# A change to a kernel

A Trainium2 kernel in Tile for eight cores. Each change is traced through the code before it is run; then its result is given, and at the end why.

## The inputs

From the reference program:

~~~python
kernel_name = 'mk_flamingo_gated_d1_seqx_r8_bae4a1'
~~~

The reference program's inputs, by name, type and shape, before any split over the cores:

~~~text
x: bfloat16 [8, 128, 256]
ctx_2048: bfloat16 [8, 128, 256]
g_xattn: bfloat16 [1]
g_ffn: bfloat16 [1]
L0_xattn_ssm_kernel: bfloat16 [16, 256]
L0_xattn_D: bfloat16 [16]
L0_ffn_w_gate: bfloat16 [1024, 256]
L0_ffn_w_up: bfloat16 [1024, 256]
L0_ffn_w_down: bfloat16 [256, 1024]
~~~

## The kernel

This version passes the check below.

~~~python
import concourse.bass as bass
from concourse import mybir
from concourse.libnrt import PhysicalAddress, get_dma_mask_from_physical
from concourse.masks import make_identity
from concourse.replica_groups import logical_to_physical_core_id
BF = mybir.dt.bfloat16
F16 = mybir.dt.float16
F32 = mybir.dt.float32
U16 = mybir.dt.uint16
ALU = mybir.AluOpType
ACT = mybir.ActivationFunctionType
AX = mybir.AxisListType
WOFF = 130.0
AOFF = 1536.0
EPS = 1e-5
def input_shard_spec():
    ax = ("core_a", "core_b", "hbm")
    return {
        "x": (None, ax, None),
        "ctx_2048": (None, ax, None),
        "L0_xattn_ssm_kernel": (ax, None),
        "L0_xattn_D": (ax,),
    }
def kernel(tc, ins, outs):
    with tc.sbuf_pool(name="sb", bufs=1) as sb, \
            tc.psum_pool(name="psA", bufs=4) as psA, \
            tc.psum_pool(name="psT", bufs=2) as psT, \
            tc.psum_pool(name="psB", bufs=1) as psB:
        with tc.manual_schedule():
            y, every, col, cc = body(tc, ins, sb, psA, psT, psB)
        finish(tc, outs[0], y, every, col, cc)
def body(tc, ins, sb, psA, psT, psB):
    nc = tc.nc
    V, S, G, T = nc.vector, nc.scalar, nc.gpsimd, nc.tensor
    def st(shape, dt, name):
        return sb.tile(shape, dt, name=name)
    kp = st([1, 2, 384], BF, "kp")
    xr = st([128, 256], BF, "xr")
    kr = st([128, 256], BF, "kr")
    gg = st([128, 4], BF, "gg")
    M = st([128, 2, 256], BF, "M")
    wT = [st([128, 2, 1024], BF, "wgT"), st([128, 2, 1024], BF, "wuT"), st([128, 8, 256], BF, "wdT")]
    wnames = ["L0_ffn_w_gate", "L0_ffn_w_up", "L0_ffn_w_down"]
    ident = st([128, 128], BF, "ident")
    G.dma_start(out=xr[:], in_=ins["x"][:, :, :].rearrange("b m l -> m b l"))
    make_identity(nc, ident[:])
    G.dma_start(out=gg[:, 0:1], in_=ins["g_xattn"][:].partition_broadcast(128))
    def load_w(k, hf):
        nc.sync.dma_start_transpose(out=wT[k][:, :, hf * 512:(hf + 1) * 512],
                                    in_=ins[wnames[k]][hf * 512:(hf + 1) * 512, :])
    V.memset(kp[:, :, 0:128], 0.0)
    nc.sync.dma_start(out=kp[0:1, :, 128:384], in_=ins["L0_xattn_ssm_kernel"][:, :].unsqueeze(0))
    nc.sync.dma_start(out=kr[:], in_=ins["ctx_2048"][:, :, :].rearrange("b m l -> m b l"))
    nc.sync.dma_start(out=gg[:, 2:4], in_=ins["L0_xattn_D"][:].partition_broadcast(128))
    load_w(0, 0)
    load_w(0, 1)
    load_w(1, 0)
    load_w(1, 1)
    nc.sync.dma_start_transpose(out=wT[2][:], in_=ins[wnames[2]][:, :])
    identh = st([128, 128], F16, "identh")
    ones = st([128, 128], F32, "ones")
    cst = st([128, 5], F32, "cst")
    onec = st([128, 1], BF, "onec")
    negc = st([128, 1], BF, "negc")
    tg = st([128, 2], F32, "tg")
    wu_ = st([128, 1], F32, "wu_")
    dsc = st([128, 2], F32, "dsc")
    C = st([128, 2, 257], BF, "C")
    Dd = st([128, 2, 128], BF, "Dd")
    wsrc = st([128, 512], BF, "wsrc")
    V.memset(cst[:, 0:1], -0.5)
    V.memset(cst[:, 1:2], -WOFF)
    V.memset(cst[:, 2:3], -AOFF)
    V.memset(cst[:, 3:4], AOFF)
    V.memset(cst[:, 4:5], WOFF)
    S.activation(wu_[:], cst[:, 0:1], ACT.Sigmoid)
    kap = kp[:, :, :]
    for h in range(2):
        (S, G)[h].dma_start(out=M[:, h, :], in_=bass.AP(
            kap.tensor, kap.offset + 128 + 384 * h, [list(kap.ap[0]), [-1, 128], [1, 256]]))
    V.memset(wsrc[:], 0.0)
    V.memset(negc[:], -WOFF)
    V.memset(onec[:], 1.0)
    V.memset(ones[:], 1.0 / 262144.0)
    V.memset(C[:], -1.0 / 256.0)
    V.memset(C[:, :, 256:257], 1.0 / 256.0)
    misc = psB.tile([128, 512], F32, name="misc")
    def warm(n, cols=128):
        for _ in range(n):
            T.matmul(misc[:, 512 - cols:512], lhsT=wsrc[:, 0:128], rhs=wsrc[:, 0:cols], start=True, stop=True)
    warm(9, 256)
    s6 = st([128, V.BN_STATS_DIM], F32, "s6")
    mv1 = st([128, V.BN_AGGR_DIM], F32, "mv1")
    rs1 = st([128, 1], F32, "rs1")
    rt1 = st([128, 1], F32, "rt1")
    kT = st([128, 2, 128], BF, "kT")
    xTr = st([128, 2, 128], BF, "xTr")
    qT = st([128, 2, 128], BF, "qT")
    qn = st([128, 256], BF, "qn")
    kv = st([128, 2, 2, 8, 8, 8], BF, "kv")
    S.copy(dsc[:], gg[:, 2:4])
    for lb in range(2):
        V.tensor_tensor(out=C[:, lb, lb * 128:(lb + 1) * 128], in0=C[:, lb, lb * 128:(lb + 1) * 128], in1=ident[:], op=ALU.add)
    V.tensor_copy(identh[:], ident[:])
    V.bn_stats(s6[:], xr[:])
    kTp = psT.tile([128, 2, 128], BF, name="tp", tag="tp")
    for s in range(2):
        T.transpose(kTp[:, s, :], kr[:, s * 128:(s + 1) * 128], ident[:])
    xTp = psT.tile([128, 2, 128], BF, name="tp", tag="tp")
    for s in range(2):
        T.transpose(xTp[:, s, :], xr[:, s * 128:(s + 1) * 128], ident[:])
    V.bn_aggr(mv1[:], s6[:])
    for hh in range(2):
        V.tensor_scalar(out=Dd[:, hh, :], in0=ident[:], scalar1=dsc[:, hh:hh + 1], scalar2=None, op0=ALU.mult)
    S.copy(kT[:], kTp[:])
    S.copy(xTr[:], xTp[:])
    S.activation(tg[:, 0:1], gg[:, 0:1], ACT.Tanh)
    G.tensor_scalar(out=rs1[:], in0=mv1[:, 1:2], scalar1=1.0, scalar2=EPS, op0=ALU.mult, op1=ALU.add)
    G.tensor_tensor(out=rs1[:], in0=rs1[:], in1=cst[:, 0:1], op=ALU.pow)
    G.tensor_tensor(out=rt1[:], in0=rs1[:], in1=tg[:, 0:1], op=ALU.mult)
    warm(6)
    def mk_kv(E, s, h):
        a = kT[:, s, h * 64:(h + 1) * 64].rearrange("p (i b) -> p i b", i=8)
        E.tensor_tensor(
            out=kv[:, s, h], in0=a.unsqueeze(2).to_broadcast([128, 8, 8, 8]),
            in1=a.unsqueeze(1).to_broadcast([128, 8, 8, 8]), op=ALU.mult)
    x1 = psB.tile([128, 257], F32, name="x1")
    mk_kv(V, 0, 0)
    for s in range(2):
        T.matmul(x1[:], lhsT=xTr[:, s, :], rhs=C[:, s, :], start=(s == 0), stop=False)
    mk_kv(V, 0, 1)
    V.tensor_scalar(out=qn[:], in0=xr[:], scalar1=mv1[:, 0:1], scalar2=rt1[:], op0=ALU.subtract, op1=ALU.mult)
    mk_kv(V, 1, 0)
    mk_kv(G, 1, 1)
    G.dma_start(out=gg[:, 1:2], in_=ins["g_ffn"][:].partition_broadcast(128))
    every = st([128, 8, 256], BF, "every")
    P = st([128, 2, 8, 2, 64], BF, "P")
    Y = {}
    for lb, h in ((0, 0), (0, 1), (1, 0), (1, 1)):
        Y[lb, h] = psA.tile([128, 8, 8, 8], F32, name="Y", tag="Y")
    for h in range(2):
        T.matmul(Y[0, h][:], lhsT=Dd[:, h, :], rhs=kv[:, 0, h], start=True, stop=False)
    qTp = psT.tile([128, 2, 128], BF, name="tp", tag="tp")
    warm(2)
    for s in range(2):
        T.transpose(qTp[:, s, :], qn[:, s * 128:(s + 1) * 128], ident[:])
    for h in range(2):
        T.matmul(Y[0, h][:], lhsT=M[:, h, 0:128], rhs=kv[:, 0, h], start=False, stop=True)
    part = st([128, 6], F32, "part")
    junk = st([128, 2048], BF, "junk")
    junk2 = st([128, 256], BF, "junk2")
    wq = [st([128, 2, 1024], BF, "wgq"), st([128, 2, 1024], BF, "wuq"), st([128, 8, 256], BF, "wdq")]
    ws = [st([128, 1], F32, f"ws{k}") for k in range(3)]
    wi = [st([128, 1], F32, f"wi{k}") for k in range(3)]
    wv = [st([128, 2048], BF, f"wv{k}") for k in range(3)]
    wa = st([128, 1024], BF, "wa")
    wflat = [wT[k][:].rearrange("p a b -> p (a b)") for k in range(3)]
    qflat = [wq[k][:].rearrange("p a b -> p (a b)") for k in range(3)]
    def absum(k, hf):
        if k < 2:
            a = wT[k][:, :, hf * 512:(hf + 1) * 512]
        else:
            a = wT[k][:, hf * 4:(hf + 1) * 4, :]
        o = junk[:, hf * 1024:(hf + 1) * 1024].rearrange("p (a b) -> p a b", a=a.shape[1])
        S.activation(o, a, ACT.Abs, accum_out=part[:, 2 * k + hf:2 * k + hf + 1])
    def tot_mm(k):
        T.matmul(misc[:, 2 * k:2 * k + 2], lhsT=ones[:], rhs=part[:, 2 * k:2 * k + 2], start=True, stop=True)
    def tot_scale(k):
        V.tensor_scalar(out=ws[k][:], in0=misc[:, 2 * k:2 * k + 1], scalar1=misc[:, 2 * k + 1:2 * k + 2], scalar2=EPS,
                        op0=ALU.add, op1=ALU.add)
    def tot_recip(k):
        V.reciprocal(wi[k][:], ws[k][:])
    def round_(k, E=None, lo=0, hi=2048):
        (E or V).tensor_scalar(out=wv[k][:, lo:hi], in0=wflat[k][:, lo:hi], scalar1=wi[k][:], scalar2=WOFF, op0=ALU.mult, op1=ALU.add)
    def clip_(k, c=None, n=None):
        o, i = wq[k][:], wv[k][:].rearrange("p (a b) -> p a b", a=2)
        if c is not None:
            o, i = o[:, c, :], i[:, c, :]
        else:
            o, i = o[:, :, n * 512:(n + 1) * 512], i[:, :, n * 512:(n + 1) * 512]
        V.tensor_scalar(out=o, in0=i, scalar1=WOFF - 1, scalar2=WOFF + 1, op0=ALU.max, op1=ALU.min)
    def qmult(lb, h, i0=0, i1=8, src=None):
        q = qT[:, lb, h * 64:(h + 1) * 64].rearrange("p (i b) -> p i b", i=8)[:, i0:i1]
        V.tensor_tensor(out=P[:, lb, i0:i1, h, :].rearrange("p i (j b) -> p i j b", j=8),
                        in0=(src if src is not None else Y[lb, h])[:, i0:i1],
                        in1=q.unsqueeze(2).to_broadcast([128, i1 - i0, 8, 8]), op=ALU.mult)
    def x1_mm(lb, i0=0, i1=8, last=False):
        for i in range(i0, i1):
            T.matmul(x1[:], lhsT=P[:, lb, i].rearrange("p h x -> p (h x)"), rhs=C[:, lb, :],
                     start=False, stop=(last and i == i1 - 1))
    absum(0, 0)
    V.tensor_copy(qT[:], qTp[:])
    qmult(0, 0)
    for h in range(2):
        T.matmul(Y[1, h][:], lhsT=Dd[:, h, :], rhs=kv[:, 1, h], start=True, stop=False)
        T.matmul(Y[1, h][:], lhsT=M[:, h, 128:256], rhs=kv[:, 0, h], start=False, stop=False)
        T.matmul(Y[1, h][:], lhsT=M[:, h, 0:128], rhs=kv[:, 1, h], start=False, stop=True)
    absum(0, 1)
    qmult(0, 1)
    tot_mm(0)
    x1_mm(0)
    qmult(1, 0)
    absum(1, 0)
    tot_scale(0)
    qmult(1, 1, 0, 4)
    tot_recip(0)
    round_(0, G, 0, 1024)
    x1_mm(1, 0, 4)
    qmult(1, 1, 4, 8)
    round_(0, G, 1024, 2048)
    x1_mm(1, 4, 8, last=True)
    absum(1, 1)
    rs2 = st([128, 1], F32, "rs2")
    ssq = st([128, 1], F32, "ssq")
    mean = st([128, 1], F32, "mean")
    x1s = st([128, 256], F32, "x1s")
    am = st([128, 1], F32, "am")
    am2 = st([128, 1], F32, "am2")
    a2 = st([128, 1], F32, "a2")
    sx = st([128, 1], F32, "sx")
    xq = st([128, 256], F16, "xq")
    xT = st([128, 2, 128], BF, "xT")
    V.tensor_reduce(out=am[:], in_=x1[:, 0:256], axis=AX.X, op=ALU.max, apply_absolute_value=True)
    V.tensor_scalar(out=am2[:], in0=am[:], scalar1=EPS ** 1.5, scalar2=1.0 / 127.0, op0=ALU.max, op1=ALU.mult)
    V.reciprocal(a2[:], am2[:])
    S.activation(junk2[:], x1[:, 0:256], ACT.Square, accum_out=ssq[:])
    V.tensor_scalar(out=xq[:], in0=x1[:, 0:256], scalar1=a2[:], scalar2=AOFF, op0=ALU.mult, op1=ALU.add)
    clip_(0, c=0)
    warm(14)
    tot_mm(1)
    tot_scale(1)
    xqp = psT.tile([128, 2, 128], F16, name="tp", tag="tp")
    for s in range(2):
        T.transpose(xqp[:, s, :], xq[:, s * 128:(s + 1) * 128], identh[:])
    S.activation(xT[:], xqp[:], ACT.Identity, bias=cst[:, 2:3])
    warm(5)
    clip_(0, c=1)
    tot_recip(1)
    G.tensor_scalar(out=rs2[:], in0=ssq[:], scalar1=1.0 / 256.0, scalar2=EPS, op0=ALU.mult, op1=ALU.add)
    G.tensor_tensor(out=rs2[:], in0=rs2[:], in1=cst[:, 0:1], op=ALU.pow)
    round_(1)
    absum(2, 0)
    fg = st([128, 1], F32, "fg")
    fu = st([128, 1], F32, "fu")
    fi = st([128, 1], F32, "fi")
    cu = st([128, 1], F32, "cu")
    bg = st([128, 1], F32, "bg")
    G.tensor_tensor(out=sx[:], in0=am2[:], in1=rs2[:], op=ALU.mult)
    G.tensor_tensor(out=fg[:], in0=sx[:], in1=ws[0][:], op=ALU.mult)
    for c in range(2):
        T.matmul(misc[:, 8:9], lhsT=xT[:, c, :], rhs=negc[:], start=(c == 0), stop=(c == 1))
    S.activation(bg[:], misc[:, 8:9], ACT.Identity, scale=fg[:])
    S.copy(cu[:], misc[:, 8:9])
    G.tensor_tensor(out=fu[:], in0=sx[:], in1=ws[1][:], op=ALU.mult)
    h = st([128, 2, 512], F32, "h")
    sig = st([128, 2, 512], F32, "sig")
    gps, ups = [], []
    def ffn_mm(k, n, lst):
        p = psA.tile([128, 512], F32, name="Y", tag="Y")
        for c in range(2):
            T.matmul(p[:], lhsT=xT[:, c, :], rhs=wq[k][:, c, n * 512:(n + 1) * 512], start=(c == 0), stop=(c == 1))
        lst.append(p)
    ffn_mm(0, 0, gps)
    ffn_mm(0, 1, gps)
    S.activation(sig[:, 0, :], gps[0][:], ACT.Sigmoid, bias=bg[:], scale=fg[:])
    clip_(1, n=0)
    clip_(1, n=1)
    S.activation(sig[:, 1, :], gps[1][:], ACT.Sigmoid, bias=bg[:], scale=fg[:])
    ffn_mm(1, 0, ups)
    V.tensor_scalar(out=wa[:].bitcast(U16), in0=wflat[2][:, 1024:2048].bitcast(U16), scalar1=0x7FFF, scalar2=None, op0=ALU.bitwise_and)
    for k in range(8):
        T.matmul(misc[:, 6:7], lhsT=wa[:, k * 128:(k + 1) * 128], rhs=onec[:], start=(k == 0), stop=(k == 7))
    S.copy(part[:, 5:6], misc[:, 6:7])
    ffn_mm(1, 1, ups)
    tot_mm(2)
    hm = st([128, 2], F32, "hm")
    hA = st([128, 1], F32, "hA")
    hs = st([128, 1], F32, "hs")
    ah = st([128, 1], F32, "ah")
    fl = st([128, 1], F32, "fl")
    V.reciprocal(fi[:], fu[:])
    for n in range(2):
        V.scalar_tensor_tensor(out=h[:, n, :], in0=ups[n][:], scalar=cu[:], in1=sig[:, n, :], op0=ALU.add, op1=ALU.mult)
        V.tensor_reduce(out=hm[:, n:n + 1], in_=h[:, n, :], axis=AX.X, op=ALU.max, apply_absolute_value=True)
        if n == 0:
            tot_scale(2)
            V.tensor_scalar(out=fl[:], in0=fi[:], scalar1=EPS, scalar2=hm[:, 0:1], op0=ALU.mult, op1=ALU.max)
            tot_recip(2)
            V.tensor_scalar(out=hA[:], in0=fl[:], scalar1=1.0 / 127.0, scalar2=None, op0=ALU.mult)
            round_(2, G, 0, 1024)
            S.activation(wv[2][:, 1024:2048], wflat[2][:, 1024:2048], ACT.Identity, scale=wi[2][:], bias=cst[:, 4:5])
    S.activation(tg[:, 1:2], gg[:, 1:2], ACT.Tanh)
    S.copy(mean[:], x1[:, 256:257])
    S.activation(x1s[:], x1[:, 0:256], ACT.Identity, bias=mean[:])
    V.scalar_tensor_tensor(out=hs[:], in0=hm[:, 1:2], scalar=1.0 / 127.0, in1=hA[:], op0=ALU.mult, op1=ALU.max)
    V.reciprocal(ah[:], hs[:])
    for hf in range(2):
        S.activation(qflat[2][:, hf * 1024:(hf + 1) * 1024], wv[2][:, hf * 1024:(hf + 1) * 1024], ACT.Sign, bias=cst[:, 1:2])
    col = tc.collective(replica_groups=[list(range(8))], shared_outs=[every[:]], sems=1)
    cc = col.__enter__()
    c1 = st([128, 1], F32, "c1")
    c2 = st([128, 1], F32, "c2")
    c3 = st([128, 1], F32, "c3")
    G.tensor_tensor(out=c1[:], in0=fu[:], in1=ws[2][:], op=ALU.mult)
    G.tensor_tensor(out=c2[:], in0=c1[:], in1=tg[:, 1:2], op=ALU.mult)
    G.tensor_tensor(out=c3[:], in0=c2[:], in1=hs[:], op=ALU.mult)
    hq = st([128, 8, 128], F16, "hq")
    hT = st([128, 8, 128], BF, "hT")
    dn = psB.tile([128, 257], F32, name="x1")[:, 0:256]
    V.tensor_scalar(out=hq[:, 0:4, :].rearrange("p a b -> p (a b)"), in0=h[:, 0, :], scalar1=ah[:], scalar2=AOFF,
                    op0=ALU.mult, op1=ALU.add)
    V.tensor_scalar(out=hq[:, 4:8, :].rearrange("p a b -> p (a b)"), in0=h[:, 1, :], scalar1=ah[:], scalar2=AOFF,
                    op0=ALU.mult, op1=ALU.add)
    warm(30)
    for n in range(2):
        hp = psT.tile([128, 4, 128], F16, name="tp", tag="tp")
        for k in range(4):
            T.transpose(hp[:, k, :], hq[:, n * 4 + k, :], identh[:])
        V.tensor_scalar(out=hT[:, n * 4:(n + 1) * 4, :], in0=hp[:], scalar1=AOFF, scalar2=None, op0=ALU.subtract)
    for c in range(8):
        T.matmul(dn, lhsT=hT[:, c, :], rhs=wq[2][:, c, :], start=(c == 0), stop=(c == 7))
    y = st([128, 256], BF, "y")[:]
    V.scalar_tensor_tensor(out=y, in0=dn, scalar=c3[:], in1=x1s[:], op0=ALU.mult, op1=ALU.add)
    return y, every, col, cc
def finish(tc, out, y, every, col, cc):
    nc = tc.nc
    ov = out[:, :, :].rearrange("b (r m) l -> m b r l", r=8)
    (recv,) = cc.sems
    for arm in tc.SwitchCoreId([mybir.EngineType.Pool, mybir.EngineType.SP], n=128):
        me = arm.logical % 8
        cores = [PhysicalAddress.from_phys(logical_to_physical_core_id(arm.logical - me + r, 0), node_id=0)
                 for r in range(8)]
        masks = [get_dma_mask_from_physical(p.phys, cores[0].phys) for p in cores]
        cc.remote_dma(every[:, me, :], y, remote_sem=recv, pid=cores[0].pnc, routing_id=cores[0].rid,
                      dma_engine_mask=masks[me])
        if me == 0:
            cc.wait_inc(recv, sum(bin(m).count("1") for m in masks), acquire=[every[:]])
            nc.sync.dma_start(out=ov, in_=every[:])
    col.__exit__(None, None, None)
~~~

## The check

Each version is built for the chip and then run in the instruction-level simulator with its race detector on. The run must end, and the outputs must be finite and agree with the reference within bounds. A version can fail by a data race, a semaphore race, a deadlock, NaN or inf, wrong values, a read of memory that it has not written, or a refusal by the build. The simulator fills memory that was never written with NaN and refuses most reads of bytes that still belong to an earlier tile. Tile gives a tile its slot at its first write; tiles of one tag take their slots in the order in which the code first writes them, while other ready work may be reordered; a deadlock over slots is found when the kernel is built.

## Change 1, to the kernel above

~~~diff
--- before.py
+++ after.py
@@ -42,16 +42,16 @@
     wT = [st([128, 2, 1024], BF, "wgT"), st([128, 2, 1024], BF, "wuT"), st([128, 8, 256], BF, "wdT")]
     wnames = ["L0_ffn_w_gate", "L0_ffn_w_up", "L0_ffn_w_down"]
     ident = st([128, 128], BF, "ident")
-    G.dma_start(out=xr[:], in_=ins["x"][:, :, :].rearrange("b m l -> m b l"))
+    G.dma_start(out=kr[:], in_=ins["ctx_2048"][:, :, :].rearrange("b m l -> m b l"))
     make_identity(nc, ident[:])
-    G.dma_start(out=gg[:, 0:1], in_=ins["g_xattn"][:].partition_broadcast(128))
+    G.dma_start(out=gg[:, 2:4], in_=ins["L0_xattn_D"][:].partition_broadcast(128))
     def load_w(k, hf):
         nc.sync.dma_start_transpose(out=wT[k][:, :, hf * 512:(hf + 1) * 512],
                                     in_=ins[wnames[k]][hf * 512:(hf + 1) * 512, :])
     V.memset(kp[:, :, 0:128], 0.0)
+    nc.sync.dma_start(out=xr[:], in_=ins["x"][:, :, :].rearrange("b m l -> m b l"))
     nc.sync.dma_start(out=kp[0:1, :, 128:384], in_=ins["L0_xattn_ssm_kernel"][:, :].unsqueeze(0))
-    nc.sync.dma_start(out=kr[:], in_=ins["ctx_2048"][:, :, :].rearrange("b m l -> m b l"))
-    nc.sync.dma_start(out=gg[:, 2:4], in_=ins["L0_xattn_D"][:].partition_broadcast(128))
+    nc.sync.dma_start(out=gg[:, 0:1], in_=ins["g_xattn"][:].partition_broadcast(128))
     load_w(0, 0)
     load_w(0, 1)
     load_w(1, 0)
@@ -88,7 +88,7 @@
     def warm(n, cols=128):
         for _ in range(n):
             T.matmul(misc[:, 512 - cols:512], lhsT=wsrc[:, 0:128], rhs=wsrc[:, 0:cols], start=True, stop=True)
-    warm(9, 256)
+    warm(6, 256)
     s6 = st([128, V.BN_STATS_DIM], F32, "s6")
     mv1 = st([128, V.BN_AGGR_DIM], F32, "mv1")
     rs1 = st([128, 1], F32, "rs1")
@@ -98,27 +98,28 @@
     qT = st([128, 2, 128], BF, "qT")
     qn = st([128, 256], BF, "qn")
     kv = st([128, 2, 2, 8, 8, 8], BF, "kv")
-    S.copy(dsc[:], gg[:, 2:4])
     for lb in range(2):
         V.tensor_tensor(out=C[:, lb, lb * 128:(lb + 1) * 128], in0=C[:, lb, lb * 128:(lb + 1) * 128], in1=ident[:], op=ALU.add)
     V.tensor_copy(identh[:], ident[:])
     V.bn_stats(s6[:], xr[:])
+    xTp = psT.tile([128, 2, 128], BF, name="tp", tag="tp")
+    for s in range(2):
+        T.transpose(xTp[:, s, :], xr[:, s * 128:(s + 1) * 128], ident[:])
+    warm(2)
     kTp = psT.tile([128, 2, 128], BF, name="tp", tag="tp")
     for s in range(2):
         T.transpose(kTp[:, s, :], kr[:, s * 128:(s + 1) * 128], ident[:])
-    xTp = psT.tile([128, 2, 128], BF, name="tp", tag="tp")
-    for s in range(2):
-        T.transpose(xTp[:, s, :], xr[:, s * 128:(s + 1) * 128], ident[:])
     V.bn_aggr(mv1[:], s6[:])
+    V.tensor_copy(xTr[:], xTp[:])
+    S.copy(kT[:], kTp[:])
+    S.activation(tg[:, 0:1], gg[:, 0:1], ACT.Tanh)
+    S.copy(dsc[:], gg[:, 2:4])
     for hh in range(2):
-        V.tensor_scalar(out=Dd[:, hh, :], in0=ident[:], scalar1=dsc[:, hh:hh + 1], scalar2=None, op0=ALU.mult)
-    S.copy(kT[:], kTp[:])
-    S.copy(xTr[:], xTp[:])
-    S.activation(tg[:, 0:1], gg[:, 0:1], ACT.Tanh)
+        S.activation(Dd[:, hh, :], ident[:], ACT.Copy, scale=dsc[:, hh:hh + 1])
     G.tensor_scalar(out=rs1[:], in0=mv1[:, 1:2], scalar1=1.0, scalar2=EPS, op0=ALU.mult, op1=ALU.add)
     G.tensor_tensor(out=rs1[:], in0=rs1[:], in1=cst[:, 0:1], op=ALU.pow)
     G.tensor_tensor(out=rt1[:], in0=rs1[:], in1=tg[:, 0:1], op=ALU.mult)
-    warm(6)
+    warm(4)
     def mk_kv(E, s, h):
         a = kT[:, s, h * 64:(h + 1) * 64].rearrange("p (i b) -> p i b", i=8)
         E.tensor_tensor(
@@ -128,9 +129,8 @@
     mk_kv(V, 0, 0)
     for s in range(2):
         T.matmul(x1[:], lhsT=xTr[:, s, :], rhs=C[:, s, :], start=(s == 0), stop=False)
+    V.tensor_scalar(out=qn[:], in0=xr[:], scalar1=mv1[:, 0:1], scalar2=rt1[:], op0=ALU.subtract, op1=ALU.mult)
     mk_kv(V, 0, 1)
-    V.tensor_scalar(out=qn[:], in0=xr[:], scalar1=mv1[:, 0:1], scalar2=rt1[:], op0=ALU.subtract, op1=ALU.mult)
-    mk_kv(V, 1, 0)
     mk_kv(G, 1, 1)
     G.dma_start(out=gg[:, 1:2], in_=ins["g_ffn"][:].partition_broadcast(128))
     every = st([128, 8, 256], BF, "every")
@@ -138,14 +138,19 @@
     Y = {}
     for lb, h in ((0, 0), (0, 1), (1, 0), (1, 1)):
         Y[lb, h] = psA.tile([128, 8, 8, 8], F32, name="Y", tag="Y")
-    for h in range(2):
-        T.matmul(Y[0, h][:], lhsT=Dd[:, h, :], rhs=kv[:, 0, h], start=True, stop=False)
     qTp = psT.tile([128, 2, 128], BF, name="tp", tag="tp")
-    warm(2)
+    warm(6)
     for s in range(2):
         T.transpose(qTp[:, s, :], qn[:, s * 128:(s + 1) * 128], ident[:])
-    for h in range(2):
-        T.matmul(Y[0, h][:], lhsT=M[:, h, 0:128], rhs=kv[:, 0, h], start=False, stop=True)
+    def y_mm(lb, h):
+        T.matmul(Y[lb, h][:], lhsT=Dd[:, h, :], rhs=kv[:, lb, h], start=True, stop=False)
+        if lb:
+            T.matmul(Y[1, h][:], lhsT=M[:, h, 128:256], rhs=kv[:, 0, h], start=False, stop=False)
+        T.matmul(Y[lb, h][:], lhsT=M[:, h, 0:128], rhs=kv[:, lb, h], start=False, stop=True)
+    y_mm(0, 0)
+    y_mm(0, 1)
+    y_mm(1, 0)
+    y_mm(1, 1)
     part = st([128, 6], F32, "part")
     junk = st([128, 2048], BF, "junk")
     junk2 = st([128, 256], BF, "junk2")
@@ -172,13 +177,13 @@
         V.reciprocal(wi[k][:], ws[k][:])
     def round_(k, E=None, lo=0, hi=2048):
         (E or V).tensor_scalar(out=wv[k][:, lo:hi], in0=wflat[k][:, lo:hi], scalar1=wi[k][:], scalar2=WOFF, op0=ALU.mult, op1=ALU.add)
-    def clip_(k, c=None, n=None):
+    def clip_(k, E=None, c=None, n=None):
         o, i = wq[k][:], wv[k][:].rearrange("p (a b) -> p a b", a=2)
         if c is not None:
             o, i = o[:, c, :], i[:, c, :]
         else:
             o, i = o[:, :, n * 512:(n + 1) * 512], i[:, :, n * 512:(n + 1) * 512]
-        V.tensor_scalar(out=o, in0=i, scalar1=WOFF - 1, scalar2=WOFF + 1, op0=ALU.max, op1=ALU.min)
+        (E or V).tensor_scalar(out=o, in0=i, scalar1=WOFF - 1, scalar2=WOFF + 1, op0=ALU.max, op1=ALU.min)
     def qmult(lb, h, i0=0, i1=8, src=None):
         q = qT[:, lb, h * 64:(h + 1) * 64].rearrange("p (i b) -> p i b", i=8)[:, i0:i1]
         V.tensor_tensor(out=P[:, lb, i0:i1, h, :].rearrange("p i (j b) -> p i j b", j=8),
@@ -190,25 +195,25 @@
                      start=False, stop=(last and i == i1 - 1))
     absum(0, 0)
     V.tensor_copy(qT[:], qTp[:])
+    mk_kv(V, 1, 0)
     qmult(0, 0)
-    for h in range(2):
-        T.matmul(Y[1, h][:], lhsT=Dd[:, h, :], rhs=kv[:, 1, h], start=True, stop=False)
-        T.matmul(Y[1, h][:], lhsT=M[:, h, 128:256], rhs=kv[:, 0, h], start=False, stop=False)
-        T.matmul(Y[1, h][:], lhsT=M[:, h, 0:128], rhs=kv[:, 1, h], start=False, stop=True)
     absum(0, 1)
     qmult(0, 1)
     tot_mm(0)
     x1_mm(0)
-    qmult(1, 0)
+    qmult(1, 0, 0, 5)
     absum(1, 0)
     tot_scale(0)
-    qmult(1, 1, 0, 4)
+    qmult(1, 1, 0, 5)
     tot_recip(0)
     round_(0, G, 0, 1024)
-    x1_mm(1, 0, 4)
-    qmult(1, 1, 4, 8)
-    round_(0, G, 1024, 2048)
-    x1_mm(1, 4, 8, last=True)
+    x1_mm(1, 0, 5)
+    qmult(1, 0, 5, 8)
+    qmult(1, 1, 5, 8)
+    round_(0, V, 1024, 2048)
+    clip_(0, c=1)
+    clip_(0, G, c=0)
+    x1_mm(1, 5, 8, last=True)
     absum(1, 1)
     rs2 = st([128, 1], F32, "rs2")
     ssq = st([128, 1], F32, "ssq")
@@ -224,22 +229,24 @@
     V.tensor_scalar(out=am2[:], in0=am[:], scalar1=EPS ** 1.5, scalar2=1.0 / 127.0, op0=ALU.max, op1=ALU.mult)
     V.reciprocal(a2[:], am2[:])
     S.activation(junk2[:], x1[:, 0:256], ACT.Square, accum_out=ssq[:])
+    absum(2, 0)
     V.tensor_scalar(out=xq[:], in0=x1[:, 0:256], scalar1=a2[:], scalar2=AOFF, op0=ALU.mult, op1=ALU.add)
-    clip_(0, c=0)
-    warm(14)
+    tot_scale(1)
+    V.tensor_scalar(out=wa[:].bitcast(U16), in0=wflat[2][:, 1024:2048].bitcast(U16), scalar1=0x7FFF, scalar2=None, op0=ALU.bitwise_and)
     tot_mm(1)
-    tot_scale(1)
+    warm(16)
     xqp = psT.tile([128, 2, 128], F16, name="tp", tag="tp")
     for s in range(2):
         T.transpose(xqp[:, s, :], xq[:, s * 128:(s + 1) * 128], identh[:])
-    S.activation(xT[:], xqp[:], ACT.Identity, bias=cst[:, 2:3])
-    warm(5)
-    clip_(0, c=1)
+    for k in range(8):
+        T.matmul(misc[:, 6:7], lhsT=wa[:, k * 128:(k + 1) * 128], rhs=onec[:], start=(k == 0), stop=(k == 7))
     tot_recip(1)
+    V.tensor_scalar(out=xT[:], in0=xqp[:], scalar1=AOFF, scalar2=None, op0=ALU.subtract)
+    warm(2)
+    S.copy(part[:, 5:6], misc[:, 6:7])
     G.tensor_scalar(out=rs2[:], in0=ssq[:], scalar1=1.0 / 256.0, scalar2=EPS, op0=ALU.mult, op1=ALU.add)
     G.tensor_tensor(out=rs2[:], in0=rs2[:], in1=cst[:, 0:1], op=ALU.pow)
     round_(1)
-    absum(2, 0)
     fg = st([128, 1], F32, "fg")
     fu = st([128, 1], F32, "fu")
     fi = st([128, 1], F32, "fi")
@@ -267,32 +274,26 @@
     clip_(1, n=1)
     S.activation(sig[:, 1, :], gps[1][:], ACT.Sigmoid, bias=bg[:], scale=fg[:])
     ffn_mm(1, 0, ups)
-    V.tensor_scalar(out=wa[:].bitcast(U16), in0=wflat[2][:, 1024:2048].bitcast(U16), scalar1=0x7FFF, scalar2=None, op0=ALU.bitwise_and)
-    for k in range(8):
-        T.matmul(misc[:, 6:7], lhsT=wa[:, k * 128:(k + 1) * 128], rhs=onec[:], start=(k == 0), stop=(k == 7))
-    S.copy(part[:, 5:6], misc[:, 6:7])
+    tot_mm(2)
     ffn_mm(1, 1, ups)
-    tot_mm(2)
+    S.activation(tg[:, 1:2], gg[:, 1:2], ACT.Tanh)
+    S.copy(mean[:], x1[:, 256:257])
+    S.activation(x1s[:], x1[:, 0:256], ACT.Identity, bias=mean[:])
     hm = st([128, 2], F32, "hm")
-    hA = st([128, 1], F32, "hA")
     hs = st([128, 1], F32, "hs")
     ah = st([128, 1], F32, "ah")
     fl = st([128, 1], F32, "fl")
     V.reciprocal(fi[:], fu[:])
+    G.tensor_scalar(out=fl[:], in0=fi[:], scalar1=EPS, scalar2=1.0, op0=ALU.mult, op1=ALU.mult)
     for n in range(2):
         V.scalar_tensor_tensor(out=h[:, n, :], in0=ups[n][:], scalar=cu[:], in1=sig[:, n, :], op0=ALU.add, op1=ALU.mult)
-        V.tensor_reduce(out=hm[:, n:n + 1], in_=h[:, n, :], axis=AX.X, op=ALU.max, apply_absolute_value=True)
         if n == 0:
             tot_scale(2)
-            V.tensor_scalar(out=fl[:], in0=fi[:], scalar1=EPS, scalar2=hm[:, 0:1], op0=ALU.mult, op1=ALU.max)
-            tot_recip(2)
-            V.tensor_scalar(out=hA[:], in0=fl[:], scalar1=1.0 / 127.0, scalar2=None, op0=ALU.mult)
-            round_(2, G, 0, 1024)
-            S.activation(wv[2][:, 1024:2048], wflat[2][:, 1024:2048], ACT.Identity, scale=wi[2][:], bias=cst[:, 4:5])
-    S.activation(tg[:, 1:2], gg[:, 1:2], ACT.Tanh)
-    S.copy(mean[:], x1[:, 256:257])
-    S.activation(x1s[:], x1[:, 0:256], ACT.Identity, bias=mean[:])
-    V.scalar_tensor_tensor(out=hs[:], in0=hm[:, 1:2], scalar=1.0 / 127.0, in1=hA[:], op0=ALU.mult, op1=ALU.max)
+    tot_recip(2)
+    round_(2, G, 0, 1024)
+    S.activation(wv[2][:, 1024:2048], wflat[2][:, 1024:2048], ACT.Identity, scale=wi[2][:], bias=cst[:, 4:5])
+    V.tensor_reduce(out=hm[:, 0:1], in_=h[:].rearrange("p a b -> p (a b)"), axis=AX.X, op=ALU.max, apply_absolute_value=True)
+    V.tensor_scalar(out=hs[:], in0=hm[:, 0:1], scalar1=fl[:], scalar2=1.0 / 127.0, op0=ALU.max, op1=ALU.mult)
     V.reciprocal(ah[:], hs[:])
     for hf in range(2):
         S.activation(qflat[2][:, hf * 1024:(hf + 1) * 1024], wv[2][:, hf * 1024:(hf + 1) * 1024], ACT.Sign, bias=cst[:, 1:2])
~~~

### Trace

1. Hunks in order.
- Loads: `kr` and `gg[:, 2:4]` move to the G queue, `xr` and `gg[:, 0:1]` to sync.
- Warm counts change (tail of `misc`, 256 or 128 columns).
- psT tag `tp`: `xTp` now precedes `kTp`; `xTr` is copied on V; `dsc` is copied later; `Dd` is built by S.
- `qn` comes ahead of `mk_kv(V, 0, 1)`; `mk_kv(V, 1, 0)` leaves this place.
- The Y matmuls are gathered in `y_mm`, with four calls, and `warm(6)` precedes the `qTp` transposes.
- `clip_` gains an engine argument.
- `mk_kv(V, 1, 0)` reappears after the `qT` copy; the `qmult` and `x1_mm` splits become 5+3; `round_` and `clip_` of weight 0 are reordered.
- `absum(2, 0)`, the `wa` mask and its column sum come earlier; `tot_scale(1)` and `tot_mm(1)` change order; `xT` is made on V.
- `tot_mm(2)`, `tg[:, 1:2]`, `mean` and `x1s` come earlier; `hA` goes; `fl`, `hm` and `hs` change.

2. Loads. Each destination has one writer: `xr`, `kr`, `gg[:, 0:1]`, `gg[:, 2:4]`, `gg[:, 1:2]`. `V.bn_stats(s6[:], xr[:])`, the transposes and `S.copy(dsc[:], gg[:, 2:4])` are all written below the DMAs that feed them. The dtypes match, so no DMA casts. This hunk closes.

3. psT has two slots under `tp`. First writes come in the order xTp, kTp, qTp, xqp, hp, hp. The third, qTp, needs xTp or kTp released; xTp's reader `V.tensor_copy(xTr[:], xTp[:])` stands above and needs nothing from qTp. No cycle appears.

4. `Dd`: `S.activation(Dd[:, hh, :], ident[:], ACT.Copy, scale=dsc[:, hh:hh + 1])` has a [128, 1] fp32 scale, and the Trainium skill (ScalarE: Activation LUTs) states that the scale may be a per-partition pointer operand. `dsc` is written one statement above on S. Legal and ordered.

5. kv. The tile is `[128, 2, 2, 8, 8, 8]`, indexed `kv[:, s, h]`. Its writers in code order are now `mk_kv(V, 0, 0)`, `mk_kv(V, 0, 1)`, `mk_kv(G, 1, 1)`, then the block of `y_mm` calls, and only later `mk_kv(V, 1, 0)`.
- `y_mm(0, 0)`: `rhs=kv[:, 0, h]` with h=0, written. The `if lb` is false. Good.
- `y_mm(0, 1)`: reads kv[0,1], written. Good.
- `y_mm(1, 0)`: the first matmul is `T.matmul(Y[lb, h][:], lhsT=Dd[:, h, :], rhs=kv[:, lb, h], start=True, stop=False)`, which reads kv[:, 1, 0]. The second reads kv[:, 0, 0], the third kv[:, 1, 0] again.
- `y_mm(1, 1)`: reads kv[1,1], written by G.
Question: who has written kv[:, 1, 0] before `y_mm(1, 0)`? Of the four quarters of 512 columns, (0,0), (0,1) and (1,1) are written; (1,0) is not. The old code had `mk_kv(V, 1, 0)` above its Y[1, h] matmuls.

6. Could the later write still come first at run time? Dependencies are recorded from the access history as instructions are traced: a read followed by a write of the same bytes is a write-after-read, so `mk_kv(V, 1, 0)` has to wait for `y_mm(1, 0)`. Under `tc.manual_schedule()` the written order stands on each engine; between VectorE and TensorE it is that edge that holds, and reordering of ready work could not cross it. V runs `V.tensor_copy(qT[:], qTp[:])`, then meets `mk_kv(V, 1, 0)`, which waits on TensorE. TensorE waits for nothing from it, so there is no deadlock and no race; the matmul consumes bytes of kv that no instruction has written. kv has one name and one slot, so no earlier tile supplies these bytes. The suspicion holds.

7. Consequence: kv[:, 1, 0] holds NaN fill. Y[1, 0] would take NaN, then `qmult(1, 0, 0, 5)`, `x1_mm(1, 0, 5)` and x1.

8. `qmult` and `x1_mm` splits: i runs 0..4, then 5..7, for both heads. `x1_mm(1, 0, 5)` reads P[:, 1, 0..4] after both heads wrote them; 5..7 likewise. stop falls at i=7 only. Closed.

9. Weight 0: `round_(0, G, 0, 1024)` writes wv[0][0:1024] and `round_(0, V, 1024, 2048)` the rest. `clip_(0, c=1)` reads 1024:2048 and `clip_(0, G, c=0)` reads 0:1024, both below their writers. G has only SBUF operands here. Closed.

10. misc columns 2:4. The new order is `tot_scale(1)`, the `wa` mask, then `tot_mm(1)`. `tot_scale(1)` reads `misc[:, 2:3]` and `misc[:, 3:4]`. Writers so far: warm on 256:512 or 384:512, and `tot_mm(0)` on 0:2. Columns 2 and 3 have no writer yet. By the same tracing, `tot_mm(1)` becomes a write that waits for this read. ws[1] and `tot_recip(1)` would then come from unwritten PSUM: a second instance of the same fault.

11. Remaining places. part[:, 4:5] is written by `absum(2, 0)` and part[:, 5:6] by `S.copy(part[:, 5:6], misc[:, 6:7])`, both above `tot_mm(2)`. `V.tensor_scalar(out=xT[:], in0=xqp[:], ...)` reads one PSUM operand on V. `fl` is written by G from `fi` below the reciprocal and read by `hs` later. `hm[:, 0:1]` is reduced over both halves after the loop has written h. x1s is read from x1 before `dn` takes that slot. These close.

12. Weighing: both faults lie on every schedule, since the code order itself puts the reader ahead of the writer. The first met is the `y_mm(1, 0)` read of kv[:, 1, 0], before x1 is formed; the misc read comes later. Neither is a race, because the traced write-after-read edge orders them. The forecast is a read of never-written memory, with NaN the nearest alternative name for the same event.

Verdict before the run: it reads memory that it has not written, or goes out of bounds (chance of passing: 4 in 100).

### Result

The version read memory that it had not written, or went out of bounds.

~~~text
concourse.bass_interp.WorkerFailure: Worker process crashed during simulation: 1 (exit code 1), 2 (exit code 1), 3 (exit code 1), 4 (exit code 1), 5 (exit code 1), 6 (exit code 1), 7 (exit code 1), 8 (exit code 1)
Worker 1 raised RuntimeError: Attempt to read data for sbuf tensor kv_172 (id: 34) accessed memory that's uninitialized
(The other workers' errors are in this exception's `raised`, and on stderr.)
~~~

## Trying a fix

Step 5 found it: the message's `kv_172` on worker 1 is the tile `kv`, whose quarter `kv[:, 1, 0]` is read by `y_mm(1, 0)` above `mk_kv(V, 1, 0)`. Step 10's slip, `tot_scale(1)` above `tot_mm(1)`, is of the same kind and is mended too.

~~~diff
--- before.py
+++ after.py
@@ -150,6 +150,4 @@
     y_mm(0, 0)
     y_mm(0, 1)
-    y_mm(1, 0)
-    y_mm(1, 1)
     part = st([128, 6], F32, "part")
     junk = st([128, 2048], BF, "junk")
@@ -197,4 +195,6 @@
     V.tensor_copy(qT[:], qTp[:])
     mk_kv(V, 1, 0)
+    y_mm(1, 0)
+    y_mm(1, 1)
     qmult(0, 0)
     absum(0, 1)
@@ -232,7 +232,7 @@
     absum(2, 0)
     V.tensor_scalar(out=xq[:], in0=x1[:, 0:256], scalar1=a2[:], scalar2=AOFF, op0=ALU.mult, op1=ALU.add)
+    tot_mm(1)
     tot_scale(1)
     V.tensor_scalar(out=wa[:].bitcast(U16), in0=wflat[2][:, 1024:2048].bitcast(U16), scalar1=0x7FFF, scalar2=None, op0=ALU.bitwise_and)
-    tot_mm(1)
     warm(16)
     xqp = psT.tile([128, 2, 128], F16, name="tp", tag="tp")
~~~

Both readers now stand below their writers, so they wait for the data. The order of instructions within VectorE and within TensorE stays as the change wrote it, and no tile is added. The new waits form no cycle: `kT` feeds `mk_kv(V, 1, 0)`, and `absum(1, 1)` feeds `tot_mm(1)` without VectorE. The remaining risk is a fault in the later hunks that the crash hid, such as a value error; the trace gives no sign of one. Chance of passing: 88 in 100.

The patched version passed the check.

The run confirms that the version with all four edits passes the check; it was not run on a chip. No run tested the `misc` edits alone, so step 10's fault rests on the code order. The patch cures both faults and gives up only the unbroken block of four `y_mm` calls. Moving `mk_kv(V, 1, 0)` above `y_mm(1, 0)` would also give the read its writer, but would change the order on VectorE.

## Why change 1 failed

The deciding rule, that never-written bytes may not be read by a plain matmul such as this one, is the checker's and shows in the message; the order comes from the code. In the starting kernel the producer of kv[:, 1, 0] stood above the Y[1, h] matmuls, and `tot_mm(1)` stood directly above its reader, so each read waited for its data.

On a chip the values would be wrong too (not run): the matmul would multiply whatever bytes kv[:, 1, 0] held into Y[1, 0] and on into x1.

The trace in hindsight. Step 5 decided it, and step 6 showed that the later write could not come ahead of the read. The message settles the doubt between an uninitialized read and NaN: the read itself was refused, so the NaN that step 7 carries on into Y[1, 0] and x1 was never reached. The second fault, in step 10, is real in the code, but no message reports it, since the first stopped the run. The patched version has neither.

To carry over. When a change moves readers or writers of a tile, list for each part that is read the writer that stands above its first read in code order; Tile turns a writer placed below into a write-after-read wait.
